# A change to a kernel

A Trainium2 kernel in raw Bass. Each change is traced through the code before it is run; then its result is given, and at the end why.

## The inputs

The reference program's inputs, by name, type and shape:

~~~text
x: float32 [1, 256, 256]
ctx_1024: float32 [1, 4096, 256]
fside_BxSxS2_0: float32 [1, 256, 4096]
mask_BxSxS2_ik1: int32 [1, 256, 4096]
mask_Bx1xS2_bf1: bool [1, 1, 4096]
L0_xattn_wq_k: float32 [256, 256]
L0_xattn_wq_b: float32 [256]
L0_xattn_wk_k: float32 [256, 256]
L0_xattn_wk_b: float32 [256]
L0_xattn_wv_k: float32 [256, 256]
L0_xattn_wv_b: float32 [256]
L0_xattn_wo_k: float32 [256, 256]
L0_xattn_wo_b: float32 [256]
L0_attn_Wq: float32 [256, 256]
L0_attn_Wk: float32 [256, 256]
L0_attn_Wv: float32 [256, 256]
L0_attn_Wo: float32 [256, 256]
L0_ffn_router_w: float32 [256, 8]
L0_ffn_router_b: float32 [8]
L0_ffn_expert_w: float32 [8, 256, 256]
L0_ffn_expert_b: float32 [8, 256]
L1_xattn_wq_kernel: float32 [256, 256]
L1_xattn_wq_bias: float32 [256]
L1_xattn_wk_kernel: float32 [256, 256]
L1_xattn_wk_bias: float32 [256]
L1_xattn_wv_kernel: float32 [256, 256]
L1_xattn_wv_bias: float32 [256]
L1_xattn_wo_kernel: float32 [256, 256]
L1_xattn_wo_bias: float32 [256]
L1_attn_g: float32 [1, 1, 256]
L1_attn_b: float32 [1, 1, 256]
L1_attn_w_qkv: float32 [256, 3072]
L1_attn_w_out: float32 [1024, 256]
L1_attn_b_out: float32 [256]
L1_ffn_Wg: float32 [8, 256]
L1_ffn_W1: float32 [8, 512, 256]
L1_ffn_W2: float32 [8, 256, 512]
L1_ffn_W3: float32 [8, 512, 256]
L2_xattn_Wk: float32 [256, 256]
L2_xattn_bk: float32 [256]
L2_xattn_Wv: float32 [256, 256]
L2_xattn_bv: float32 [256]
L2_xattn_Wq: float32 [256, 256]
L2_xattn_bq: float32 [256]
L2_xattn_Wo: float32 [256, 256]
L2_xattn_bo: float32 [256]
L2_attn_W1: float32 [256, 256]
L2_attn_b1: float32 [256]
L2_attn_W2: float32 [256, 256]
L2_attn_b2: float32 [256]
L2_attn_W3: float32 [256, 256]
L2_attn_b3: float32 [256]
L2_attn_W4: float32 [256, 256]
L2_attn_b4: float32 [256]
L2_ffn_Wg: float32 [8, 256, 256]
L2_ffn_Wu: float32 [8, 256, 256]
L2_ffn_Wd: float32 [8, 256, 256]
L2_ffn_Wr: float32 [256, 8]
L2_ffn_temperature: float32 [1]
L3_xattn_Wq: float32 [256, 256]
L3_xattn_bq: float32 [256]
L3_xattn_Wk: float32 [256, 256]
L3_xattn_bk: float32 [256]
L3_xattn_Wv: float32 [256, 256]
L3_xattn_bv: float32 [256]
L3_xattn_Wo: float32 [256, 256]
L3_xattn_bo: float32 [256]
L3_attn_gamma: float32 [256]
L3_attn_beta: float32 [256]
L3_attn_Wg: float32 [256, 256]
L3_attn_bg: float32 [256]
L3_attn_Wc: float32 [256, 256]
L3_attn_bc: float32 [256]
L3_ffn_w1: float32 [256, 1024]
L3_ffn_b1: float32 [1024]
L3_ffn_w2: float32 [1024, 256]
L3_ffn_b2: float32 [256]
~~~

## The kernel

This version passes the check below. Parts that the changes do not touch are left out, as marked.

~~~python
import math
from contextlib import ExitStack
import concourse.bass as bass
from concourse import mybir
F32 = mybir.dt.float32
BF16 = mybir.dt.bfloat16
I32 = mybir.dt.int32
U32 = mybir.dt.uint32
U8 = mybir.dt.uint8
ALU = mybir.AluOpType
ACT = mybir.ActivationFunctionType
AX = mybir.AxisListType
P = 128
D = 256
NT = 256
QT = NT // P
CT = D // P
KEYS = 4096
KT = KEYS // P
H = 16
HD = D // H
LAYERS = 4
CHUNK = 512
NCHUNK = KEYS // CHUNK
GROUP = 4
NGROUP = KT // GROUP
UNROLL = 4
Q_SCALE = float(HD) ** -0.5
KEYED = 2
SHIELDED = 1
NORM_FILL, FOLD_FILL, TOP_FILL = 16, 6, 28
SOFTMAX_FILL, SCAN_FILL = 12, 12
NEG = -(2.0 ** 100)
E = 8
EPS = 1e-5
PARTS_BESIDE = [3, 2, 2]
PAIRS = [(k, q) for k, n in enumerate(PARTS_BESIDE) for q in range(n)]
R_MAX = 96
R_MASK = R_MAX + 3
ROW_AT = [HD * i for i in range(6)] + [R_MASK + 1]
R_ALL = R_MASK + 1 + HD
K_DONE = 16 * len(PAIRS)
# ... lines 43 to 48 stand in the diff
class Sems:
    def __init__(self, nc, ctx, prefix):
        self.nc, self.prefix, self.made = nc, prefix, {}
        ctx.callback(self.clear)
    def clear(self):
        for sem in self.made.values():
            self.nc.sync.sem_clear(sem)
            self.nc.release_semaphore(sem)
    def __call__(self, name):
        if name not in self.made:
            self.made[name] = self.nc.alloc_semaphore(f"{self.prefix}_{name}")
        return self.made[name]
class Chain:
    def __init__(self, eng, sem):
        self.eng, self.sem, self.n = eng, sem, 0
    def __call__(self, ins):
        self.n += 1
        ins.then_inc(self.sem, 1)
        self.eng.wait_ge(self.sem, self.n)
def wait_apart(eng, sem, value, least):
    value = value if isinstance(value, int) else eng.to_reg(value)
    eng.wait_ge(sem, least)
    eng.wait_ge(sem, value)
class Count:
    def __init__(self):
        self.n = 0
    def next(self):
        self.n += 1
        return self.n - 1
class Core:
    pass
class Stage:
    def __init__(self, S):
        self.S = S
        self.on_sync = self.on_tensor = self.on_scalar = self.on_vector = self.on_gpsimd = lambda eng: None
    def sync(self, f):
        self.on_sync = f
    def tensor(self, f):
        self.on_tensor = f
    def scalar(self, f):
        self.on_scalar = f
    def vector(self, f):
        self.on_vector = f
    def gpsimd(self, f):
        self.on_gpsimd = f
def run_in_turn(nc, first, second, third):
    with nc.Block() as block:
        @block.sync
        def _(sp):
            first.on_sync(sp)
            second.on_sync(sp)
            third.on_sync(sp)
        @block.tensor
        def _(pe):
            first.on_tensor(pe)
            second.on_tensor(pe)
            third.on_tensor(pe)
        @block.scalar
        def _(act):
            first.on_scalar(act)
            second.on_scalar(act)
            third.on_scalar(act)
        @block.vector
        def _(dve):
            first.on_vector(dve)
            second.on_vector(dve)
            third.on_vector(dve)
        @block.gpsimd
        def _(pool):
            first.on_gpsimd(pool)
            second.on_gpsimd(pool)
            third.on_gpsimd(pool)
def norm_dve(c, dve, S, src, dst, n=0):
    for t in range(QT):
        dve.bn_stats(c.stats[:, t, :], src[:, t, :]).then_inc(S("norm_stats"), 1)
    dve.wait_ge(S("norm_stats"), QT * (n + 1))
    for t in range(QT):
        dve.bn_aggr(c.moments[:, t, :], c.stats[:, t, :]).then_inc(S("norm_moments"), 1)
    dve.wait_ge(S("norm_moments"), QT * (n + 1))
    dve.tensor_scalar(c.var[:, :], c.moments[:, :, 1], EPS, None, ALU.add).then_inc(S("norm_var"), 1)
# ... lines 129 to 132 left out
def norm_pool(c, pool, S, n=0):
# ... lines 134 to 136 left out
    for ct in range(CT):
        for t in range(QT):
            ins = pe.transpose(c.ps[:, bank, ct * NT + t * P:ct * NT + (t + 1) * P],
                               src[:, t, ct * P:(ct + 1) * P], c.ident[:, :])
    ins.then_inc(S(name), 1)
def keep_warm(c, pe, n, bank=7):
    for _ in range(n):
        pe.matmul(c.ps[:, bank, :], c.identb[:, :], c.idle[:, :], start=True, stop=True)
def by_tokens_pe(c, pe, out, srcT, w, bias, n_ct=CT):
    for t in range(QT):
        if bias is not None:
            pe.matmul(out[t], c.ones[0:1, 0:P], bias, start=True, stop=False)
        for ct in range(n_ct):
            ins = pe.matmul(out[t], srcT[:, ct, t * P:(t + 1) * P], w[:, ct, :],
                            start=(ct == 0 and bias is None), stop=(ct == n_ct - 1))
    return ins
def add_stream_dve(c, dve, S, bank):
    dve.tensor_tensor(c.x[:, :, :], c.ps[:, bank, :].rearrange("p (t d) -> p t d", t=QT), c.x[:, :, :],
                      ALU.add).then_inc(S("x_added"), 1)
    dve.wait_ge(S("x_added"), 1)
class Operands:
    def __init__(self, c, ctx):
        self.c = c
        self.kop = ctx.enter_context(c.nc.sbuf_tensor("kop", [P, UNROLL, KEYS], BF16))
        self.vraw = ctx.enter_context(c.nc.sbuf_tensor("vraw", [P, UNROLL, KT * HD], F32))
        self.S = Sems(c.nc, ctx, "ops")
    def load_piece(self, eng, l, h, piece):
        u = h % UNROLL
        if piece < len(PAIRS):
            at = ROW_AT[piece]
            eng.dma_start(self.kop[at:at + HD, u, :], self.c.kparts[l, PAIRS[piece][0], HD * h:HD * (h + 1), :])\
               .then_inc(self.S(f"k_loaded{u}"), 16)
        if piece == len(PAIRS):
            eng.dma_start(self.vraw[:, u, :].rearrange("p (n x) -> p n x", n=V_UNITS),
                          self.c.vals[l, :, :].rearrange("p (n h x) -> p n h x", n=V_UNITS, h=H)[:, :, h, :])\
               .then_inc(self.S(f"v_loaded{u}"), 16)
    def load(self, eng, l, h):
        for piece in range(len(PAIRS) + 1):
            self.load_piece(eng, l, h, piece)
    def load_first(self, eng, l):
        for h in range(UNROLL):
            self.load(eng, l, h)
    def load_q(self, eng, sem, heads, pieces):
        for rows, at in pieces:
            eng.dma_start(self.c.qop[at:at + rows.stop - rows.start, heads, :], self.c.qparts[rows, heads, :])\
               .then_inc(sem, 16)
class QueryParts:
    def __init__(self, c, l, rest, qp):
        self.c, self.l, self.rest, self.qp = c, l, rest, qp
    def half(self, tile, mt):
        return tile[:, mt * NT:(mt + 1) * NT]
    def project(self, pe, S, banks):
        c = self.c
        for mt in range(CT):
            for ct in range(CT):
                ins = pe.matmul(c.ps[:, banks[mt], 0:NT], c.wq[:, ct, mt * P:(mt + 1) * P], c.xT[:, ct, :],
                                start=(ct == 0), stop=(ct == CT - 1))
            ins.then_inc(S("q_psum"), 1)
    def first_and_second(self, act, S, banks):
        c = self.c
        for mt in range(CT):
            act.wait_ge(S("q_psum"), mt + 1)
            act.activation(self.half(self.qp[:, 0, :], mt), c.ps[:, banks[mt], 0:NT], ACT.Identity,
                           bias=c.bq[:, self.l, mt:mt + 1]).then_inc(S("q_part0"), 1)
        for mt in range(CT):
            act.wait_ge(S("q_rested"), mt + 1)
            act.activation(self.half(self.qp[:, 1, :], mt), self.half(self.rest, mt), ACT.Copy).then_inc(S("q_part1"), 1)
    def rest_and_third(self, dve, S, banks):
        c = self.c
        for mt in range(CT):
            dve.wait_ge(S("q_part0"), mt + 1)
            dve.scalar_tensor_tensor(out=self.half(self.rest, mt), in0=c.ps[:, banks[mt], 0:NT],
                                     scalar=c.bq[:, self.l, mt:mt + 1], in1=self.half(self.qp[:, 0, :], mt),
                                     op0=ALU.add, op1=ALU.subtract).then_inc(S("q_rested"), 1)
        for mt in range(CT):
            dve.wait_ge(S("q_part1"), mt + 1)
            dve.tensor_tensor(self.half(self.qp[:, 2, :], mt), self.half(self.rest, mt), self.half(self.qp[:, 1, :], mt),
                              ALU.subtract).then_inc(S("q_part2"), 1)
    def store(self, sp, S):
        for part in range(3):
# ... lines 217 to 222 stand in the diff
        self.c.ops.load_q(eng, self.c.ops.S("q_first"), slice(0, UNROLL), Q_BESIDE[2 * half:2 * half + 2])
    def load_rest(self, sp):
        self.c.ops.load_q(sp, self.c.ops.S("q_rest"), slice(UNROLL, H), Q_BESIDE)
def project_context(c):
    nc = c.nc
    NK = CT * NCHUNK
    NV, VSLOTS = V_UNITS, 2
    VB = KT // NV
    PIECE = CHUNK
    PIECES = 2 * QT * KEYS // LAYERS // PIECE
    FIND_AT = 5
    SLOTS, RESTS = 5, 2
    EARLY = 4
    K_BANKS, V_BANKS = (0, 1, 4, 5), (2, 3, 6, 7)
    X_BANK, Q_BANKS = 2, (3, 6)
    units = [(l, n) for l in range(LAYERS) for n in range(NK)]
    units_by = lambda slot, u: 16 * len([i for i in range(u) if i % VSLOTS == slot])
    stored_by = lambda slot, u: 16 * len([i for i in range(u) if i % SLOTS == slot])
    with ExitStack() as ctx:
        S = Sems(nc, ctx, "kv")
        sb = lambda name, shape, dt: ctx.enter_context(nc.sbuf_tensor(name, shape, dt))
        vst = sb("vst", [P, VSLOTS, H, VB, HD], F32)
        ctxT = sb("ctxT", [P, CT, KEYS], F32)
        wk = sb("wk", [P, CT, D], F32)
        wv = sb("wv", [P, CT, D], F32)
        bk = sb("bk", [P, LAYERS, CT], F32)
        bv = sb("bv", [P, 2, D], F32)
        kp = sb("kp", [P, SLOTS, 3, CHUNK], BF16)
        rest = sb("rest", [P, RESTS, CHUNK], F32)
        raw = sb("raw", [P, 2, PIECE], I32)
        q = QueryParts(c, 0, c.gT[:, KT - 2:KT, :].rearrange("p k q -> p (k q)"),
                       c.neg_k[:, KT - 6:KT, :].rearrange("p (s t) q -> p s (t q)", s=3))
        block = ctx.enter_context(nc.Block())
        ctx_v = c.a["ctxT"].rearrange("(t p) k -> p t k", p=P)
        vout = c.vals.rearrange("l p (n h k e) -> l p n h k e", n=NV, h=H, k=VB)
        key_pieces = [m for b in (1, 0) for m in range(KT // 2) if m // 2 % 2 == b]
        def mask_piece(l, i):
            raw_i, n = raw[:, i % 2, :], PIECES * l + i
            if n < 2 * PIECES:
                t, at = n % QT, PIECE * (n // QT)
                cols = slice(at, at + PIECE)
                return c.a["mask"][t * P:(t + 1) * P, cols], raw_i, c.neg_q[:, t, cols]
            first = PIECE // NT * key_pieces[n - 2 * PIECES]
            tiles_k = slice(first, first + PIECE // NT)
            return (c.a["maskT"].rearrange("(k p) q -> p k q", p=P)[:, tiles_k, :],
                    raw_i.rearrange("p (k q) -> p k q", q=NT), c.neg_k[:, tiles_k, :])
        def factor_groups(l):
            return [g for b in (1, 0) for g in range(NGROUP) if g % 2 == b][2 * l:2 * l + 2]
        blind = c.xn[:, 0, :]
        best_seen = c.xn[:, 1, 0:QT * 4].rearrange("p (t i) -> p t i", t=QT)
        most_seen, blind_q = c.xn[:, 1, 16:16 + QT], c.xn[:, 1, 32:32 + QT]
        kept = c.att[:, :, :]
        @block.sync
        def _(sp):
            def load_ctx(j):
                sp.dma_start(ctxT[:, :, j * CHUNK:(j + 1) * CHUNK], ctx_v[:, :, j * CHUNK:(j + 1) * CHUNK])\
                  .then_inc(S(f"ctx_loaded{j}"), 16)
            load_ctx(0)
            sp.dma_start(c.x[:, :, :], c.a["x"].rearrange("(t p) d -> p t d", p=P)).then_inc(S("x_loaded"), 16)
            sp.dma_start(c.bq[:, :, :], c.a["bq4"]).then_inc(S("bias_loaded"), 16)
            sp.dma_start(c.wq[:, :, :], c.a["wq4"][0, :, :].rearrange("(t p) n -> p t n", p=P)).then_inc(S("wq_loaded"), 16)
            for j in range(1, NCHUNK):
                load_ctx(j)
            for l in range(LAYERS):
                for n in range(NK):
                    u = NK * l + n
                    sp.wait_ge(S("k_split"), u + 1)
                    sp.dma_start(c.kparts[l, :, (n // NCHUNK) * P:(n // NCHUNK + 1) * P,
                                          (n % NCHUNK) * CHUNK:(n % NCHUNK + 1) * CHUNK]
                                 .rearrange("s p k -> p s k"), kp[:, u % SLOTS, :, :]).then_inc(S(f"k_stored{u % SLOTS}"), 16)
                    if l == 2 and n == NK - 2:
                        sp.wait_ge(S("blind_found"), 1)
                        for t in range(QT):
                            sp.dma_start(c.blind_row[t * P:(t + 1) * P, :], blind_q[:, t:t + 1]).then_inc(S("blind_stored"), 16)
                    if u == EARLY:
                        q.store(sp, S)
                    if u == 2 * EARLY:
                        q.load_half(sp, S, 0)
                        q.load_half(sp, S, 1)
                        q.load_rest(sp)
                    if l >= 2:
                        for i in range(2):
                            c.ops.load_piece(sp, 0, 2 * (l - 2) + n // (NK // 2), 2 * (n % (NK // 2)) + i)
                for n in range(NV):
                    b = NV * l + n
                    sp.wait_ge(S("v_staged"), KT * l + VB * (n + 1))
                    sp.dma_start(vout[l, :, n, :, :, :], vst[:, b % VSLOTS, :, :, :])\
                      .then_inc(c.ops.S(f"v_stored{b % VSLOTS}"), 16)
# ... lines 311 to 313 left out
                if l == 1:
                    for slot in range(SLOTS):
                        sp.wait_ge(S(f"k_stored{slot}"), stored_by(slot, NK))
                    for slot in range(VSLOTS):
                        sp.wait_ge(c.ops.S(f"v_stored{slot}"), units_by(slot, NV))
                    sp.wait_ge(S("kop_ones"), UNROLL)
# ... lines 320 to 413 left out
        def _(dve):
            dve.memset(c.qop[96:P, :, :], 0.0).then_inc(S("qop_set"), 1)
# ... lines 416 to 449 left out
            for l in range(LAYERS):
# ... lines 451 to 465 left out
                for k in range(KT):
                    v, b = KT * l + k, NV * l + k // VB
                    dve.wait_ge(S("v_psum"), v + 1)
                    if k % VB == 0 and b >= VSLOTS:
                        dve.wait_ge(c.ops.S(f"v_stored{b % VSLOTS}"), 16 * (b // VSLOTS))
# ... lines 471 to 474 left out
        def _(pool):
            pool.memset(c.minus_half[:, :], -0.5).then_inc(S("half_filled"), 1)
            for tile in (c.ident, c.identb):
                pool.memset(tile[:, :], 0.0).then_inc(S("filled"), 1)
            pool.wait_ge(S("filled"), 2)
            for tile in (c.ident, c.identb):
                pool.affine_select(out=tile[:, :], in_=tile[:, :], compare_op=ALU.not_equal, fill=1.0, base=0,
                                   pattern=[[-1, P]], channel_multiplier=1).then_inc(S("placed"), 1)
            pool.wait_ge(S("half_filled"), 1)
            norm_pool(c, pool, S)
            pool.wait_ge(S("wq_loaded"), 16)
            pool.tensor_scalar(c.wq[:, :, :], c.wq[:, :, :], Q_SCALE, None, ALU.mult).then_inc(S("wq_scaled"), 1)
            def third(u):
                pool.wait_ge(S("k_second"), u + 1)
                pool.tensor_tensor(kp[:, u % SLOTS, 2, :], rest[:, u % RESTS, :], kp[:, u % SLOTS, 1, :], ALU.subtract)\
                    .then_inc(S("k_split"), 1)
            for l in range(LAYERS):
                for n in range(NK):
                    third(NK * l + n)
                if l == 0:
                    fill_constants(c, pool, S)
                for i in range(PIECES):
                    pool.wait_ge(S(f"mask_loaded{i % 2}"), 16 * (PIECES // 2 * l + i // 2 + 1))
                    _, src, dst = mask_piece(l, i)
                    pool.tensor_scalar(dst, src, -1.0, -NEG, ALU.add, ALU.mult).then_inc(S("mask_made"), 1)
                    pool.wait_ge(S("mask_made"), PIECES * l + i + 1)
                    if l < 2 and i % 4 == 1:
                        u = 2 * l + i // 4
                        pool.memset(c.ops.kop[96:P, u, :], 1.0).then_inc(S("kop_ones"), 1)
                        pool.wait_ge(S("kop_ones"), u + 1)
def fill_constants(c, pool, S):
    for tile, value in ((c.idle, 1.0), (c.fold, 0.0), (c.ones, 1.0), (c.tri, 0.5), (c.den16, 0.0)):
        pool.memset(tile[:, :], value).then_inc(S("later_filled"), 1)
    pool.wait_ge(S("later_filled"), 5)
    for g in range(4):
        pool.affine_select(out=c.fold[:, :], in_=c.fold[:, :], compare_op=ALU.not_equal, fill=1.0,
                           base=-32 * g, pattern=[[-1, 32]], channel_multiplier=1).then_inc(S("later_placed"), 1)
        pool.wait_ge(S("later_placed"), g + 1)
    for at in (0, 2 * P):
        pool.affine_select(out=c.tri[:, at:at + P], in_=c.tri[:, at:at + P], compare_op=ALU.is_ge, fill=0.0,
                           base=0, pattern=[[1, P]], channel_multiplier=-1).then_inc(S("later_placed"), 1)
    pool.memset(c.den16[:, HD:HD + 1], 1.0).then_inc(S("later_placed"), 1)
    pool.iota(c.count8_i[:, :], pattern=[[1, E]], base=0, channel_multiplier=0).then_inc(S("later_placed"), 1)
    pool.wait_ge(S("later_placed"), 8)
    pool.tensor_copy(c.count8[:, :], c.count8_i[:, :]).then_inc(S("later_placed"), 1)
    pool.wait_ge(S("later_placed"), 9)
def queries(c, l, ctx):
    S = Sems(c.nc, ctx, f"q{l}")
    sb = lambda name, shape, dt: ctx.enter_context(c.nc.sbuf_tensor(f"{name}_q{l}", shape, dt))
    q = QueryParts(c, l, sb("qrest", [P, CT * NT], F32), sb("qp", [P, 3, CT * NT], BF16))
    warm = sb("warm", [P, 1], F32)
    banks = (1, 2)
    blind = sb("blind", [P, NT], BF16) if l == SHIELDED else None
    stage = Stage(S)
    stage.blind = blind
    @stage.vector
    def _(dve):
        norm_dve(c, dve, S, c.x, c.xn)
        dve.memset(c.qop[96:P, :, :], 0.0).then_inc(S("qop_set"), 1)
        q.rest_and_third(dve, S, banks)
        if l == SHIELDED:
            dve.wait_ge(S("masks_summed"), 1)
            dve.tensor_scalar(blind[:, :], c.ps[:, 7, 0:NT], (KEYS - 0.5) * NEG, None, ALU.is_le).then_inc(S("blind_found"), 1)
    @stage.gpsimd
    def _(pool):
        norm_pool(c, pool, S)
    @stage.tensor
    def _(pe):
        if l == SHIELDED:
            for k in range(KT):
                ins = pe.matmul(c.ps[:, 7, 0:NT], c.idle[:, 0:P], c.neg_k[:, k, :], start=(k == 0), stop=(k == KT - 1))
            ins.then_inc(S("masks_summed"), 1)
        else:
            keep_warm(c, pe, NORM_FILL)
        pe.wait_ge(S("norm_done"), QT)
        turn_pe(c, pe, S, c.xn, 0, "x_turned")
        pe.wait_ge(S("xT_ready"), 1)
        q.project(pe, S, banks)
    @stage.scalar
    def _(act):
        act.activation(warm[:, :], c.ones[:, 0:1], ACT.Exp).then_inc(S("table"), 1)
        act.wait_ge(S("x_turned"), 1)
# ... lines 557 to 572 stand in the diff
    SC = QT * NCHUNK
    LAG = 2 if weighted else 4
    NP = 2 * LAG
    AHEAD = 32 if weighted else 24
    FIRST = AHEAD // 2
    ORDER = WEIGHTED_ORDER if weighted else MASKED_ORDER if by_query else PLAIN_ORDER
    SUM_AT, TURN_AT = (1, 1) if weighted else (2, 5) if by_query else (3, 5)
    SHIELD = (2, 5, 7) if l == SHIELDED else ()
    SHARED = (0, 2, 4, 6) if weighted else ()
    RING = 3
    ops, kop, qop, vraw = c.ops, c.ops.kop, c.qop, c.ops.vraw
    S = Sems(nc, ctx, f"att{l}")
    sb = lambda name, shape, dt: ctx.enter_context(nc.sbuf_tensor(f"{name}_a{l}", shape, dt))
    vop = sb("vop", [P, 2, KT, 32], F32)
    prob = sb("prob", [P, NP, GROUP * NT], F32)
    used = sb("used", [P, NP, GROUP * NT], F32) if weighted else prob
    best = sb("best", [P, 2, SC], F32)
    nmax = sb("nmax", [P, 2, QT], F32)
    mrest = sb("mrest", [P, 2, QT], F32)
    mpart = sb("mpart", [P, 2, QT, R_MASK], BF16)
    acc = sb("acc", [P, 2, NT], F32)
    rden = sb("rden", [P, 2, QT], F32)
    dump = sb("dump", [P, 1, CHUNK] if weighted else [P, 2, 2 * CHUNK], BF16) if by_query else None
    if weighted:
        below = sb("below", [P, 2, CHUNK], F32)
        part = sb("part", [P, 4, QT, NGROUP // 2], F32)
        scale = sb("scale", [P, 4, QT, NGROUP // 2], F32)
        product = sb("product", [P, QT, NGROUP // 2], F32)
        pairs = sb("pairs", [P, QT, NGROUP // 4], F32)
        others = sb("others", [P, 2, QT], F32)
        den = sb("den", [P, 2, QT], F32)
    warm = sb("warm", [P, 1], F32)
    stage = Stage(S)
    pair = lambda b: c.ps[:, b:b + 2, :].rearrange("p b n -> p (b n)")
    first_banks = [pair(0), pair(3), pair(5)]
    last_first = [max(n for n in range(FIRST) if n % 3 == r) for r in range(3)]
    st_order = sorted((1, 2), key=lambda r: last_first[r])
    st_bank = lambda n: first_banks[st_order[n % 2]]
    sums_out = c.ps[:, 7, 0:NT]
    turn_out = c.ps[:, 7, NT:2 * NT]
    own = [g for g in range(NGROUP) if weighted and g not in SHARED]
    summed = lambda h, t, j: FIRST + SC // 2 * (h - 2) + len(own) * t + own.index(j) + 1
    shields = lambda n: len(SHIELD) * (n // NGROUP) + SHIELD.index(n % NGROUP)
    @stage.sync
    def _(sp):
        sp.dma_start(c.bo[:, :], c.a["bo4"][l:l + 1, :].to_broadcast((P, D))).then_inc(S("bias"), 16)
        sp.dma_start(c.wo[:, :, :], c.a["wo4"][l, :, :].rearrange("(t p) n -> p t n", p=P)).then_inc(S("wo"), 16)
        if l + 1 < LAYERS:
            if asked is not None:
                sp.wait_ge(asked.S("q_psum"), CT)
            sp.dma_start(c.wq[:, :, :], c.a["wq4"][l + 1, :, :].rearrange("(t p) n -> p t n", p=P))\
              .then_inc(S("wq"), 16)
        if l == 0:
            for slot in range(2):
                sp.wait_ge(ops.S(f"v_stored{slot}"), 16 * V_UNITS * LAYERS // 2)
        for h in range(H - UNROLL):
            sp.wait_ge(S("st_psum"), NGROUP * (h + 1))
            sp.wait_ge(S("v_filled"), h + 1)
            ops.load(sp, l, h + UNROLL)
        if load_next is not None:
            load_next(sp)
        if l == KEYED:
            sp.wait_ge(asked.S("mask_placed"), 16)
    @stage.tensor
    def _(pe):
# ... lines 638 to 644 stand in the diff
                pe.wait_ge(S("s_read"), i - RING + 1)
            elif i < 2:
                pe.wait_ge(S("first_read"), last_first[0] + 1)
            return c.ps[:, i % RING, :]
        def by_queries(out, at):
            h, chunk = at // SC, at % SC
            t, j = chunk // NCHUNK, chunk % NCHUNK
            return pe.matmul(out, qop[0:R_ALL, h, t * P:(t + 1) * P],
                             kop[0:R_ALL, h % UNROLL, j * CHUNK:(j + 1) * CHUNK], start=True, stop=True)
        def by_keys(h, g):
            n = NGROUP * h + g
            if n < 2:
                pe.wait_ge(S("first_read"), last_first[st_order[n]] + 1)
            elif (n - 2) % NGROUP in SHIELD:
                pe.wait_ge(S("bounded"), shields(n - 2) + 1)
            else:
                pe.wait_ge(S("exp_done"), n - 1)
            if g == 0:
                pe.wait_ge(S("max_set"), h + 1)
            for j in range(GROUP):
                k = g * GROUP + j
                added = by_query and g not in SHIELD and g not in own
                ins = pe.matmul(st_bank(n)[:, j * NT:(j + 1) * NT], kop[0:R_ALL, h % UNROLL, k * P:(k + 1) * P],
                                qop[0:R_ALL, h, :], start=(j % 2 == 0), stop=(not added and j % 2 == 1))
                if added and j % 2 == 1:
                    ins = pe.matmul(st_bank(n)[:, (j - 1) * NT:(j + 1) * NT], c.identb[:, :],
                                    c.neg_k[:, k - 1:k + 1, :], start=False, stop=True)
            ins.then_inc(S("st_psum"), 1)
        def sums(n):
            g = n % NGROUP
            pe.wait_ge(S("exp_done"), n + 1)
            for j in range(GROUP):
                pe.matmul(sums_out[32 * j:32 * j + 32, :], c.den16[:, :], prob[:, n % NP, j * NT:(j + 1) * NT],
                          start=(g == 0), stop=False, skip_group_check=True)
        def values(n):
            h, g = n // NGROUP, n % NGROUP
            if g in SHARED:
                pe.wait_ge(S("weighted_pool"), len(SHARED) * h + SHARED.index(g) + 1)
            elif weighted:
                pe.wait_ge(S("weighted"), len(own) * h + own.index(g) + 1)
            elif g in SHIELD:
                pe.wait_ge(S("shielded"), shields(n) + 1)
            else:
                pe.wait_ge(S("exp_done"), n + 1)
            for j in range(GROUP):
                ins = pe.matmul(sums_out[32 * j:32 * j + 32, :], vop[:, h % 2, g * GROUP + j, :],
                                used[:, n % NP, j * NT:(j + 1) * NT], start=(g == 0 and not weighted),
                                stop=(g == NGROUP - 1), skip_group_check=True)
            ins.then_inc(S("pv_psum"), 1)
        def two_values(first):
            for n in (first, first + 1):
                if n % NGROUP == 0:
                    h = n // NGROUP
                    pe.wait_ge(S("v_filled"), h + 1)
                    if h + 1 < H:
                        pe.wait_ge(S("max_set"), h + 2)
                    if h > 0:
                        pe.wait_ge(S("sums_read"), h)
                if weighted and n % NGROUP not in own:
                    sums(n)
            for n in (first, first + 1):
                values(n)
        def turn_max(h):
            pe.wait_ge(S("max_split"), h + 1)
            if h > 1:
                pe.wait_ge(S("sums_read"), h - 1)
            for t in range(QT):
                ins = pe.matmul(turn_out[0:R_MASK, t * P:(t + 1) * P], mpart[:, h % 2, t, :], c.identb[:, :],
                                start=True, stop=True)
            ins.then_inc(S("max_turned"), 1)
        def fold(h):
            bank = ring_bank()
            pe.wait_ge(S("sums_read"), h + 1)
            for t in range(QT):
                ins = pe.matmul(bank[:, t * 32:(t + 1) * 32], acc[:, h % 2, t * P:(t + 1) * P], c.fold[:, :],
                                start=True, stop=True)
            ins.then_inc(S("s_psum"), 1)
        for n in range(FIRST):
            if 2 * n % SC == 0:
                loaded(2 * n // SC)
# ... lines 725 to 731 left out
        for h in range(H):
            at, g, n = SC * h + AHEAD, 0, NGROUP * h - LAG
            for step in ORDER:
                if step == "C":
                    if at < SC * H:
                        if at % SC == 0:
                            loaded(at // SC)
                        by_queries(ring_bank(), at).then_inc(S("s_psum"), 1)
                    at += 1
# ... lines 741 to 757 left out
    def _(act):
        def place_max(h):
            act.wait_ge(S("max_turned"), h + 1)
            act.activation(qop[R_MAX:R_MASK, h, :], turn_out[R_MAX:R_MASK, :], ACT.Copy).then_inc(S("max_set"), 1)
# ... lines 762 to 764 left out
        if asked is None:
            act.activation(warm[:, :], c.ones[:, 0:1], ACT.Exp).then_inc(S("table"), 1)
        def sum_part(h, t, j, lowered, at):
            if h >= 4 and t == 0 and j == own[0]:
                act.wait_ge(S("gathered"), h - 3)
            act.activation(lowered, lowered, ACT.Exp, scale=-1.0, bias=best[:, h % 2, at:at + 1],
                           accum_out=part[:, h % 4, t, own.index(j):own.index(j) + 1]).then_inc(S("summed"), 1)
# ... lines 772 to 788 left out
        for h in range(H):
            at, g = SC * h + AHEAD, 0
            for step in ORDER:
                if step == "C":
                    last = at - 1
# ... lines 794 to 797 left out
                    if at < SC * H:
                        slot_of[at] = slots.next()
                    at += 1
# ... lines 801 to 823 left out
    def _(dve):
# ... lines 825 to 849 left out
        def normalise(h):
# ... lines 851 to 853 left out
            if weighted:
                dve.wait_ge(S("gathered"), h + 1)
                dve.tensor_tensor(den[:, h % 2, :], folded[:, :, HD], others[:, h % 2, :], ALU.add).then_inc(S("den_added"), 1)
                dve.wait_ge(S("den_added"), h + 1)
            dve.reciprocal(rden[:, h % 2, :], den[:, h % 2, :] if weighted else folded[:, :, HD]).then_inc(S("den_inverted"), 1)
            dve.wait_ge(S("den_inverted"), h + 1)
            dve.tensor_tensor(c.att[:, :, HD * h:HD * (h + 1)], folded[:, :, 0:HD],
                              rden[:, h % 2, :].unsqueeze(2).to_broadcast((P, QT, HD)), ALU.mult)\
# ... lines 862 to 877 left out
        for h in range(H):
            at = SC * h + AHEAD
            for step in ORDER:
                if step == "C":
                    if at < SC * H:
                        k = slots.next()
                        chunk = at % SC
# ... lines 885 to 888 left out
                        if weighted and chunk == 0:
                            dve.wait_ge(S("scaled"), QT * (at // SC - 1))
                        if chunk % NCHUNK in own:
                            lowered = below[:, at // 2 % 2, :]
                            if at >= AHEAD + 4:
                                dve.wait_ge(S("summed"), summed(at // SC, chunk // NCHUNK, chunk % NCHUNK) - 2)
                        chunk_max(best[:, at // SC % 2, chunk:chunk + 1], c.ps[:, k % RING, :], chunk // NCHUNK,
                                  chunk % NCHUNK, CHUNK, k, S("s_read"), lowered)
                        if chunk == SC - 1:
                            dve.wait_ge(S("s_read"), k + 1)
                            row_max(at // SC)
                    at += 1
# ... lines 901 to 910 left out
    def _(pool):
        step = Chain(pool, S("max_step"))
        def split(h):
# ... lines 914 to 916 left out
            part = lambda i: mpart[:, h % 2, :, R_MAX + i]
            step(pool.tensor_copy(part(0), nmax[:, h % 2, :]))
            step(pool.tensor_tensor(mrest[:, h % 2, :], nmax[:, h % 2, :], part(0), ALU.subtract))
            step(pool.tensor_copy(part(1), mrest[:, h % 2, :]))
            pool.tensor_tensor(part(2), mrest[:, h % 2, :], part(1), ALU.subtract).then_inc(S("max_split"), 1)
        def fill(h):
            u = h % UNROLL
            pool.wait_ge(ops.S(f"v_loaded{u}"), 16 * (H // UNROLL * l + h // UNROLL + 1))
            if h > 1:
                pool.wait_ge(S("pv_psum"), NGROUP * (h - 1))
            pool.tensor_copy(vop[:, h % 2, :, 0:HD], vraw[:, u, :].rearrange("p (k e) -> p k e", e=HD))\
# ... lines 928 to 939 left out
        def gather(h):
# ... lines 941 to 943 left out
            gather_step(pool.tensor_tensor(product[:, :, :], part[:, h % 4, :, :], scale[:, h % 4, :, :], ALU.mult))
# ... lines 945 to 947 left out
        def find_seen(i, g):
            pool.tensor_scalar(seen(g), seen(g), 0.0, None, ALU.is_equal).then_inc(S("seen_found"), 1)
            pool.wait_ge(S("seen_found"), 2 * i + 1)
            pool.tensor_tensor(seen(g), seen(g), asked.blind[:, :].unsqueeze(1).to_broadcast((P, GROUP, NT)), ALU.add)\
# ... lines 952 to 960 left out
        pool.memset(vop[:, :, :, HD:32], 0.0).then_inc(S("cleared"), 1)
        pool.wait_ge(S("cleared"), 2)
        pool.memset(vop[:, :, :, HD:HD + 1], 0.0 if weighted else 1.0).then_inc(S("cleared"), 1)
        pool.wait_ge(S("cleared"), 3)
        fill(0)
        if l == SHIELDED:
            pool.wait_ge(asked.S("blind_found"), 1)
# ... lines 968 to 972 left out
        if asked is not None:
            pool.wait_ge(asked.S("norm_done"), QT)
# ... lines 975 to 999 left out
    S = Sems(c.nc, ctx, f"o{l}")
# ... lines 1001 to 1020 left out
def turn_act(c, act, S, bank=0, n=0):
# ... lines 1022 to 1037 left out
        self.S = Sems(c.nc, ctx, "taylor_w")
# ... lines 1039 to 1046 left out
def taylor(c, weights):
    nc = c.nc
    G = H // 4
    with ExitStack() as ctx:
        S = Sems(nc, ctx, "taylor")
# ... lines 1052 to 1062 left out
        def _(sp):
            c.ops.load_first(sp, 1)
        @block.gpsimd
        def _(pool):
            norm_pool(c, pool, S)
            pool.memset(vop[:, :, :, HD:32], 0.0).then_inc(S("vop_zero"), 1)
            pool.wait_ge(S("vop_zero"), 1)
            pool.memset(vop[:, :, :, HD:HD + 1], 1.0).then_inc(S("vop_ones"), 1)
        @block.tensor
        def _(pe):
# ... lines 1073 to 1086 left out
            def scores(g):
                for j in range(4):
# ... lines 1089 to 1091 left out
                    rows = slice(32 * j, 32 * j + HD)
# ... lines 1093 to 1132 left out
        def _(act):
# ... lines 1134 to 1137 left out
            act.activation(vop[:, :, :, 0:HD].rearrange("p t h e -> p (t h) e"),
                           c.ps[:, 5, :].rearrange("p (n e) -> p n e", e=HD), ACT.Copy).then_inc(S("v_ready"), 1)
# ... lines 1140 to 1152 left out
        def _(dve):
# ... lines 1154 to 1157 left out
            def normalise(g):
                dve.wait_ge(S("turned_back"), g + 1)
                folded = c.ps[:, 5, 0:QT * P].rearrange("p (t j e) -> p t j e", t=QT, j=4)
                link(dve.tensor_scalar(den[:, :, :], folded[:, :, :, HD], 1e-12, None, ALU.add))
                link(dve.reciprocal(den[:, :, :], den[:, :, :]))
                dve.tensor_tensor(c.att[:, :, 64 * g:64 * g + 64].rearrange("p t (j e) -> p t j e", j=4),
                                  folded[:, :, :, 0:HD], den[:, :, :].unsqueeze(3).to_broadcast((P, QT, 4, HD)),
# ... lines 1165 to 1182 left out
        self.S = Sems(c.nc, ctx, "first_w")
# ... lines 1184 to 1199 left out
        S = Sems(nc, ctx, "first")
# ... lines 1201 to 1296 left out
def turn_scaled_act(c, act, S, scales, gb, bank=0):
# ... lines 1298 to 1311 left out
        self.S = Sems(c.nc, ctx, "frames_w")
# ... lines 1313 to 1323 left out
def frames(c, weights, load_next):
# ... lines 1325 to 1329 left out
    with ExitStack() as ctx:
        S = Sems(nc, ctx, "frames")
# ... lines 1332 to 1355 left out
        def _(sp):
# ... lines 1357 to 1359 left out
            c.ops.load_first(sp, KEYED)
            sp.wait_ge(S("neg_made"), 1)
            sp.dma_start(c.ops.kop[R_MASK:R_MASK + 1, :, :],
                         neg_row[0:1, :].unsqueeze(1).to_broadcast((1, UNROLL, KEYS))).then_inc(S("mask_placed"), 16)
            sp.wait_ge(S("mask_placed"), 16)
# ... lines 1365 to 1608 left out
class ChosenExperts:
# ... lines 1610 to 1612 left out
        self.S = Sems(c.nc, ctx, "choose")
# ... lines 1614 to 1616 left out
    def load_group(self, sp, n, w, g, name):
        src = self.c.a[f"e_w{n}"].rearrange("e (t p) n -> p (e t) n", p=P)
        half = src.shape[1] // 2
        sp.dma_start(w[:, E // 2 * g:E // 2 * (g + 1), :, :].rearrange("p e t n -> p (e t) n"),
                     src[:, g * half:(g + 1) * half, :]).then_inc(self.S(f"{name}{g}"), 16)
# ... lines 1622 to 1625 left out
def experts_choose(c, weights):
    nc = c.nc
    w1, S = weights.w1, weights.S
    HIDDEN = weights.HIDDEN
    HT = HIDDEN // P
    PLACES = NT // E
# ... lines 1632 to 1635 left out
    with ExitStack() as ctx:
# ... lines 1637 to 1653 left out
        place = sb("place", [P, PLACES], F32)
# ... lines 1655 to 1671 left out
        def _(pool):
# ... lines 1673 to 1677 left out
            pool.tensor_scalar(place[:, :], place_f[:, :], 0.5, None, ALU.mult).then_inc(S("place"), 1)
            pool.wait_ge(S("place"), 1)
# ... lines 1680 to 1769 left out
        def _(dve):
# ... lines 1771 to 1793 left out
            dve.wait_ge(S("place"), 1)
            link(dve.tensor_tensor(here[:, :, :, :], by_place(two(1)),
                                   place[:, :].unsqueeze(1).unsqueeze(1).to_broadcast((P, QT, E, PLACES)), ALU.is_equal))
# ... lines 1797 to 1811 left out
        self.S = Sems(c.nc, ctx, "plain_w")
# ... lines 1813 to 1824 left out
def plain_attention(c, weights):
    nc = c.nc
    SCALE = D ** -0.5
    with ExitStack() as ctx:
        S = Sems(nc, ctx, "plain")
# ... lines 1830 to 1843 left out
        def _(sp):
            c.ops.load_first(sp, 3)
# ... lines 1846 to 1930 left out
        self.S = Sems(c.nc, ctx, "zone_w")
# ... lines 1932 to 1947 left out
        S = Sems(nc, ctx, "zone")
# ... lines 1949 to 2031 left out
        self.S = Sems(c.nc, ctx, "last_w")
# ... lines 2033 to 2041 left out
        a, S = self.c.a, self.S
# ... lines 2043 to 2053 left out
        S = Sems(nc, ctx, "gru")
# ... lines 2055 to 2136 left out
        S = Sems(nc, ctx, "ffn")
# ... lines 2138 to 2179 left out
def program(nc, a, out, steps=None):
    ctx = ExitStack()
    with ctx:
# ... lines 2183 to 2209 left out
        c.qparts = nc.dram_tensor("qparts", (3 * HD, H, NT), BF16).ap()
        c.blind_row = nc.dram_tensor("blind_row", (NT, 1), F32).ap()
        c.vals = nc.dram_tensor("vals", (LAYERS, P, KT * D), F32).ap()
        c.ops = Operands(c, ctx)
        steps = 12 if steps is None else steps
        with ExitStack() as early:
            c.gT = early.enter_context(nc.sbuf_tensor("gT", [P, KT, NT], F32))
            for_frames = FrameWeights(c, early)
            with ExitStack() as masks:
# ... lines 2219 to 2221 left out
                with nc.sbuf_tensor("qop0", [P, H, NT], BF16) as c.qop:
# ... lines 2223 to 2249 left out
        store(c, out)
def cross(c, l, by_query, weighted, load_next=None):
    with ExitStack() as ctx:
        asked = None
        if l > 0:
            c.qop = ctx.enter_context(c.nc.sbuf_tensor(f"qop{l}", [P, H, NT], BF16))
            asked = queries(c, l, ctx)
        attended = attend(c, l, by_query, weighted, ctx, asked, load_next)
        added = project_out(c, l, ctx, attended)
        run_in_turn(c.nc, asked or Stage(None), attended, added)
def store(c, out):
    nc = c.nc
    with ExitStack() as ctx:
        S = Sems(nc, ctx, "end")
        block = ctx.enter_context(nc.Block())
        @block.sync
        def _(sp):
            sp.dma_start(out.rearrange("(t p) d -> p t d", p=P), c.x[:, :, :]).then_inc(S("stored"), 16)
            sp.wait_ge(S("stored"), 16)
# ... lines 2269 to 2280 left out
def lay_out(inputs, np):
# ... lines 2282 to 2290 left out
    turned_heads = lambda a: np.ascontiguousarray(a.reshape(*a.shape[:-1], H, HD).swapaxes(-1, -2).reshape(a.shape))
# ... lines 2292 to 2300 left out
    for w in "qk":
        spaced = np.zeros((D, H, 32), np.float32)
        spaced[:, :, :HD] = i[f"L0_attn_W{w}"].T.reshape(D, H, HD)
# ... lines 2304 to 2332 left out
~~~

## The check

Each version is built for the chip and then run in the instruction-level simulator with its race detector on. The run must end, and the outputs must be finite and agree with the reference within bounds. A version can fail by a data race, a semaphore race, a deadlock, NaN or inf, wrong values, a read of memory that it has not written, or a refusal by the build. The simulator fills memory that was never written with NaN and refuses most reads of bytes that still belong to an earlier tile. The race detector takes semaphore waits and drains, with what follows from them, as order. Queue order serves between TensorE's matmuls and transposes, except in the row-tile case below; on another engine it does not order a compute instruction's write after an earlier compute instruction's read, whatever the distance. It also counts as data races, when nothing orders them, two engines on one PSUM bank and 32-partition quadrant, reads included; two matmuls from different row tiles of one tiling mode into one bank and quadrant; and two Pool instructions in which different Q7 cores both read or both write the same 16 partitions, the cores being counted from each operand's start partition. A wait on an engine's compute instruction covers its earlier compute instructions. Most reads of SBUF or PSUM bytes last written under another tensor's name are refused, padding included.

## Change 1, to the kernel above

~~~diff
--- before.py
+++ after.py
@@ -43,6 +43,8 @@
 V_UNITS = 4
 Q_BESIDE = [(slice(0, 48), 0), (slice(0, 32), 48), (slice(0, 16), 80), (slice(16, 32), R_MASK + 1)]
 Q_DONE = 16 * len(Q_BESIDE)
+Q_PLACES = [(0, 48, 80), (16, 64, R_MASK + 1), (32,)]
+Q_PLACED = 16 * CT * 7
 WEIGHTED_ORDER = "WK CCK C V C T C WK CCK C V F C WKK CCC V C KK W CCC V".replace(" ", "")
 MASKED_ORDER = "CCK CCK CCK CVV CCK KCCKF CKCT KCCC VV".replace(" ", "")
 PLAIN_ORDER = "CCKCKCCV CCKCKCV CKCCT KF CKCCKC VV".replace(" ", "")
@@ -217,6 +219,14 @@
             sp.wait_ge(S(f"q_part{part}"), CT)
             sp.dma_start(self.c.qparts.rearrange("(s t e) h q -> s (e h) t q", s=3, t=CT)[part, :, :, :],
                          self.qp[:, part, :].rearrange("p (t q) -> p t q", t=CT)).then_inc(S("q_stored"), 16)
+    def place(self, eng, S, part):
+        eng.wait_ge(S("qop_set"), 1)
+        for t in range(CT):
+            eng.wait_ge(S(f"q_part{part}"), t + 1)
+            for at in Q_PLACES[part]:
+                eng.dma_start(self.c.qop[at + HD // CT * t:at + HD // CT * (t + 1), :, :],
+                              self.half(self.qp[:, part, :], t))\
+                   .then_inc(self.c.ops.S("q_first"), 16)
     def load_half(self, eng, S, half):
         eng.wait_ge(S("qop_set"), 1)
         eng.wait_ge(S("q_stored"), 48)
@@ -557,16 +567,15 @@
         act.activation(c.xT[:, :, :], c.ps[:, 0, :].rearrange("p (t n) -> p t n", t=CT), ACT.Copy)\
            .then_inc(S("xT_ready"), 1)
         q.first_and_second(act, S, banks)
-        q.load_half(act, S, 1)
+        q.place(act, S, 1)
     @stage.sync
     def _(sp):
         if l == KEYED:
             sp.wait_ge(S("qop_set"), 1)
             sp.dma_start(c.qop[R_MASK:R_MASK + 1, :, :], c.ops.kop[R_MAX:R_MAX + 1, 0, :]
                          .rearrange("o (h q) -> o h q", h=H)).then_inc(S("mask_placed"), 16)
-        q.store(sp, S)
-        q.load_half(sp, S, 0)
-        q.load_rest(sp)
+        q.place(sp, S, 0)
+        q.place(sp, S, 2)
     return stage
 def attend(c, l, by_query, weighted, ctx, asked, load_next):
     nc = c.nc
@@ -638,7 +647,11 @@
         slots = Count()
         def loaded(h):
             pe.wait_ge(ops.S(f"k_loaded{h % UNROLL}"), K_DONE * (H // UNROLL * l + h // UNROLL + 1))
-            pe.wait_ge(ops.S("q_first" if h < UNROLL else "q_rest"), Q_DONE * (l + 1))
+            pe.wait_ge(ops.S("q_first"), Q_DONE + Q_PLACED * l)
+            if l == 0 and h >= UNROLL:
+                pe.wait_ge(ops.S("q_rest"), Q_DONE)
+            if l == KEYED and h == 0:
+                pe.wait_ge(asked.S("mask_placed"), 16)
         def ring_bank():
             i = slots.next()
             if i >= RING:
~~~

### Trace

1. The diff, hunk by hunk.
 - Constants: `Q_PLACES` gives start rows in `qop` per query part. `Q_PLACED = 16 * CT * 7` is 224.
 - `QueryParts.place`: waits `qop_set` and `q_part{part}`, then DMAs a half of `qp` straight into `qop`, adding 16 each to `ops.S("q_first")`.
 - `queries`, scalar: `load_half(act, S, 1)` becomes `place(act, S, 1)`.
 - `queries`, sync: `store`, `load_half(…, 0)` and `load_rest` become `place` for parts 0 and 2. The trips through DRAM `qparts` and the waits on `q_stored` go with them.
 - `attend`, tensor `loaded`: new `q_first` thresholds, `q_rest` only in layer 0, and a new wait on `asked.S("mask_placed")` for layer 2.

2. Do the new destinations name the same rows as before? `Q_BESIDE` puts `qparts` rows 0–47 at 0, rows 0–31 at 48, rows 0–15 at 80 and rows 16–31 at `R_MASK + 1` = 100. With 16 rows per part, part 0 stands at 0, 48 and 80, part 1 at 16, 64 and 100, part 2 at 32. `Q_PLACES` holds exactly those. Rows 0–95 and 100–115 are all written, and `R_ALL` is 116.

3. Is the order inside a part the same? The store view `"(s t e) h q -> s (e h) t q"` has t of 2 and e of 8. Source partition p = 16e + h at half t lands in row 16s + 8t + e, head h. The new destination `at + 8 * t : at + 8 * (t + 1)` is [8, 16, 256], walked as e, h, q. The source `self.half(...)` is [128, 256], walked as (e h), q. Element 0 of source partition 17 (e=1, h=1) is flat 17·256, and in the destination that is row `at+8t+1`, head 1. For t=1, part 1, at=100, rows 108–115 are written. The values agree.

4. Is the operand pair legal? Both sides have 32768 bf16 elements, in SBUF, with no cast, so an HWDGE copy from SP or ACT is admissible. Each pattern takes its partitions only from dim 0: 8 rows in one, 128 in the other. Later destination dims stay within one partition's row of 16·256 elements, so the Trainium skill's SBUF warning about later dims stepping partitions is met. Its DMA page picks the engine count from both slowest dims, here 8 and 128, giving 8 engines; differing outer dims are thus provided for. Descriptors are few, with source runs of 512 bytes, far from 65,535. Whether the builder wants equal shapes, [8,16,256] against [128,256], no printed line decides. The skill does not say; this remains a residual risk.

5. Do the counts add up? In layer 0, `load_half` for 0 and 1 gives four DMAs on `q_first`, 64 = `Q_DONE`. `load_rest` gives 64 on `q_rest`. Each later layer gives 3+3+1 = 7 places times two halves, 14 DMAs, 224. The thresholds are 64, 288, 512 and 736 for l = 0 to 3, and each is the exact total at that layer. No wait asks for more than arrives.

6. Can a partial mix meet a wait, since the ACT and SP DMAs share the semaphore? The wait asks for the full sum, so all 14 DMAs must have finished. Could layer l+1 add early? Its DMAs need `q_part0`, which needs `q_psum`, and those matmuls stand on PE after every `loaded(h)` of layer l. Waits at an already reached value are therefore passed before new increments start. That holds the semaphore safe. `q_rest` reaches 64 in layer 0 only, and heads 4 to 15 of layer 0 are its only printed waiters; PE waits there before leaving the layer.

7. Are source bytes ready? For t=0 the SP waits `q_part0 >= 1`, set by the first ACT activation, which wrote half 0. For t=1 it waits 2. Part 2 waits likewise on DVE's `q_part2`. On ACT, `place` for part 1 waits ACT's own `q_part1`, so issue order is not relied upon. The `qp` tile is not rewritten in the layer, and PE's full `q_first` wait also finishes the DMA reads before the context frees it.

8. Do the writes into `qop` collide? The DVE memset covers rows 96–127 and increments `qop_set`. Every `place` waits for it, so rows 100–115 come after zeroing. The placed ranges are disjoint. Later `place_max` writes rows 96–98 after `max_turned`, from PE matmuls queued behind `loaded(0)`, whose wait follows the memset. `qop{l}` is a separate tensor per layer.

9. Mask row 99 in layer 2: SP waits `qop_set`, then copies 4096 ones from `kop[96, 0, :]` as [1, 16, 256]. Could PE read row 99 first? `loaded(0)` waits `mask_placed >= 16` before the first `by_queries`. Later heads follow on the same queue. The final SP wait on the same value stays. The names resolve, as `asked` exists for l=2.

10. Which orderings did the removed DRAM trip carry? `by_queries` reuses banks 0, 1 and 2, and banks 1 and 2 are read by ACT and DVE in the query split. SP issues part 2's last DMA only after `q_part2 >= 2`, behind DVE's reads of those banks, and ACT's readers precede `q_part1`. PE's `q_first` total carries both. Bank 0's ACT read precedes them through `xT_ready` as well. No bank conflict opens.

11. Does any cycle arise? SP waits on `q_part0` (ACT, after PE `project`), then `q_part2` (DVE, after `q_part1`, ACT). ACT's `place` comes after it has issued both `q_part1` instructions, so DVE never waits on that DMA. `qop_set` comes from DVE before `rest_and_third`. SP's attend part follows and its loads need PE progress, which needs only the queries' DMAs and DMAs issued ahead of those loads. PE's layer 2 `mask_placed` is issued first on SP. This closes without a cycle.

12. Clearing: `q{l}` semaphores are cleared after the block. `q_stored` is no longer made there, and `q_part*`, `qop_set` and `mask_placed` have all been waited for. Other uses of `q_first` might lie in left-out lines; none is printed.

13. Weighing: rows, order, totals, sources and PSUM reuse all close on printed lines. The riskiest new access is the SBUF-to-SBUF DMA from 128 partitions into 8 rows of `qop`, closed for ordering by `pe.wait_ge(ops.S("q_first"), Q_DONE + Q_PLACED * l)` and for values by the matching flat order. What remains open is a possible shape refusal at build. The forecast is a pass.

Verdict before the run: it passes the check (chance of passing: 77 in 100).

### Result

The version passed the check.

## Why change 1 passed

A near version failed with a data race:

~~~text
RaceCondition: Single-core race (core 0)
READ(qop2) without proper synchronization with prior op WRITE(qop2) that updates q2_mask_placed to 16, but this READ only waited on q2_mask_placed >= 0 since its last clear or decrement (17 increments before that are not counted). The prior op is SDMA packets on HWDGE queue of SP (qSPDynamicHW) engines 0,1,2,3,4,5,6,7,8,9,10,11,12,13,14,15 (#437 on engine 0).
[cut]
~~~

From that version to this one:

~~~diff
--- before.py
+++ after.py
@@ -651,4 +651,6 @@
             if l == 0 and h >= UNROLL:
                 pe.wait_ge(ops.S("q_rest"), Q_DONE)
+            if l == KEYED and h == 0:
+                pe.wait_ge(asked.S("mask_placed"), 16)
         def ring_bank():
             i = slots.next()
~~~

The weakest place is row 99 of `qop` in layer 2. SP copies it in with `mask_placed`, and PE reads it through `qop[0:R_ALL, ...]`. PE now issues `pe.wait_ge(asked.S("mask_placed"), 16)` at head 0, before its first such read. The near version lacks only that condition and wait. Its message names exactly this pair: the write to `qop2` that brings `q2_mask_placed` to 16, and a read that waited only for 0.

The kernel before the change passed without that PE wait. Likely the loads behind the copy on SP's queue protected it. The row copy spreads over 16 SDMA engines, as the message lists. The old loads of 48, 32 and 16 rows also use 16 each. The Trainium skill's DMA page says an engine's semaphore increment lands only after that engine's earlier writes, so the full old counts covered the copy. By that page's divisor rule, a new `place` DMA has slowest dims 8 and 128, hence 8 engines, leaving eight engines' share of the row uncovered.

The deciding rule, from that page and the message: before a compute instruction reads what an HWDGE DMA wrote, wait for the DMA's own full increment, unless the full increments of later DMAs on the same queue, waited for, cover every engine it used. The other totals hold too: 14 DMAs add 224 per later layer, giving 64, 288, 512 and 736.

On a chip. No chip run of this version is shown, and a pass in the simulator leaves that open.

The trace in hindsight. The forecast was right. Step 9 decided it: it asked "Could PE read row 99 first?" and closed this with the added wait. Step 4 found 8 engines, but step 10, on what the removed transfers had ordered, considered only the PSUM banks and did not connect this with the row copy. The pass settles step 4's doubt about [8, 16, 256] against [128, 256]: the build accepts it. Step 12 admitted that other `q_first` uses might stand in left-out lines; the passing run reported no fault from any.

To carry over. When HWDGE loads are replaced by ones with a smaller slowest dimension, check whether an earlier DMA on that queue was covered only by their semaphore, and whether the new loads still use every SDMA engine it used.
